# A change to a kernel

A Trainium2 kernel in raw Bass. Each change is traced through the code before it is run; then its result is given, and at the end why.

## The inputs

The reference program's inputs, by name, type and shape:

~~~text
L0_attn_x: float32 [1, 2048, 128]
L0_attn_Wk: float32 [128, 128]
L0_attn_Wv: float32 [128, 128]
L0_attn_Wr: float32 [128, 128]
L0_attn_Wo: float32 [128, 128]
L0_attn_time_decay: float32 [128]
L0_attn_time_first: float32 [128]
L0_attn_mix_k: float32 [1, 1, 128]
L0_attn_mix_v: float32 [1, 1, 128]
L0_attn_mix_r: float32 [1, 1, 128]
L0_ffn_router_w: float32 [128, 8]
L0_ffn_w1: float32 [8, 128, 512]
L0_ffn_b1: float32 [8, 512]
L0_ffn_w2: float32 [8, 128, 512]
L0_ffn_b2: float32 [8, 512]
L0_ffn_w3: float32 [8, 512, 128]
L0_ffn_b3: float32 [8, 128]
~~~

## The kernel

This version passes the check below. Parts that the changes do not touch are left out, as marked.

~~~python
import concourse.bass as bass
from concourse import mybir
from contextlib import ExitStack
def rwkv_time_mix_then_routed_moe(
    nc: bass.Bass,
    x_d: bass.AP,
    wkT_d: bass.AP,
    wvT_d: bass.AP,
    wrT_d: bass.AP,
    woT_d: bass.AP,
    cols_d: bass.AP,
    router_d: bass.AP,
# ... lines 13 to 17 left out
):
# ... lines 19 to 21 left out
    AXX = mybir.AxisListType.X
    P = 128
    T, C = x_d.shape
    E = router_d.shape[1]
    F = b1_d.shape[1]
    K = 2
    NT = T // P
    CT = 4
    CW = CT * P
    NC = T // CW
    NF = F // P
    WE = 3 * F
    NS = K * T // P + E - 1
    NSP = NS + NS % 2
    KN = K * NT
    EPS = 1e-5
    NEG = -1e38
    NB3 = E * C // P
# ... lines 40 to 42 left out
    bias_d = nc.dram_tensor("bias_rows", (3, 2, E * F), f32, kind="Internal").ap()
    with ExitStack() as ctx:
        def sb(name, shape, dt=f32):
            return ctx.enter_context(nc.sbuf_tensor(name, shape, dt))
        def sem(name):
            return ctx.enter_context(nc.semaphore(name))
        ident = sb("ident", [P, P])
        ones = sb("ones", [P, P])
        before = sb("before", [P, P])
        iota_f = sb("iota_f", [P, P])
        pair_id = sb("pair_id", [P, KN])
        sel_tmp = sb("sel_tmp", [P, P])
        sel = [sb(f"sel{i}", [P, P], f32r) for i in range(3)]
        cols = sb("cols", [C, 5])
        omix = sb("omix", [C, 3])
        wdec = sb("wdec", [C, 1])
        wdec_row = sb("wdec_row", [C, CW])
        wT = sb("wT", [C, 4, C])
        wcur = sb("wcur", [C, 3, C])
        wprev = sb("wprev", [C, 3, C])
        router = sb("router", [C, E])
        w_raw = sb("w_raw", [P, 2, WE])
        w_two = sb("w_two", [P, E * 2 * WE], f32r)
        b_raw = sb("b_raw", [P, 3, E * F // P])
        b_hi = sb("b_hi", [P, 3, E * F // P], f32r)
        b_lo = sb("b_lo", [P, 3, E * F // P], f32r)
        xs = sb("xs", [P, NT, C])
        stats = sb("stats", [P, 2 * NT, 6])
        mv = sb("mv", [P, 2 * NT, 2])
        vare = sb("vare", [P, 2 * NT])
        lnv = sb("lnv", [P, 2 * NT])
# ... lines 74 to 80 stand in the diff
        sca_i = sb("sca_i", [P, NSP], i32)
        gat_now = sb("gat_now", [P, 2], i32)
        sca_now = sb("sca_now", [P, 2], i32)
        psum = [ctx.enter_context(nc.psum_tensor(f"bank{i}", [P, 512], f32)) for i in range(8)]
        consts_ready = sem("consts_ready")
        pool_step = sem("pool_step")
        cols_in, proj_in, router_in, bias_in = sem("cols_in"), sem("proj_in"), sem("router_in"), sem("bias_in")
        x_in = [sem(f"x_in{c}") for c in range(NC)]
        wdec_exp, mix_ready, wscaled = sem("wdec_exp"), sem("mix_ready"), sem("wscaled")
        w_in = [sem("w_in0"), sem("w_in1")]
        whi_ready, wlo_ready = sem("whi_ready"), sem("wlo_ready")
        bhi_ready, blo_ready, bias_out, bias_back, bias_zero, bias_pad = (
            sem("bhi_ready"), sem("blo_ready"), sem("bias_out"), sem("bias_back"), sem("bias_zero"), sem("bias_pad"))
# ... lines 94 to 103 stand in the diff
        ea_ready, eb_ready, e1_ready, e2_ready = sem("ea_ready"), sem("eb_ready"), sem("e1_ready"), sem("e2_ready")
        pv_ready, num_ready, den_ready, n1_ready, n2_ready, n_ready, q1_ready, q_ready = (
            sem("pv_ready"), sem("num_ready"), sem("den_ready"), sem("n1_ready"), sem("n2_ready"),
            sem("n_ready"), sem("q1_ready"), sem("q_ready"))
# ... lines 108 to 115 stand in the diff
        gat_ready, sca_ready, pool_passed = sem("gat_ready"), sem("sca_ready"), sem("pool_passed")
        idx_ready, offs_ready = sem("idx_ready"), sem("offs_ready")
        rows_in = [sem("rows_in0"), sem("rows_in1")]
        rowsT_psum, xh_ready, xl_ready = sem("rowsT_psum"), sem("xh_ready"), sem("xl_ready")
        h1_psum, h2_psum, silu_ready, hid_ready = sem("h1_psum"), sem("h2_psum"), sem("silu_ready"), sem("hid_ready")
        hidT_psum, hh_ready, hl_ready = sem("hidT_psum"), sem("hh_ready"), sem("hl_ready")
        y_psum, y_ready = sem("y_psum"), sem("y_ready")
        y_out = [sem("y_out0"), sem("y_out1")]
        z_in = [sem(f"z_in{c}") for c in range(NC)]
        mixed, out_ready, out_stored = sem("mixed"), sem("out_ready"), sem("out_stored")
        def sp(name, shape, dt=f32):
            return phase.enter_context(nc.sbuf_tensor(name, shape, dt))
        with ExitStack() as phase:
            xn = sp("xn", [P, 2, CT, C])
# ... lines 130 to 142 stand in the diff
        late = ctx.enter_context(ExitStack())
        phase = late
        bias = sp("bias", [P, E * F], f32r)
        with ExitStack() as phase:
# ... lines 147 to 149 left out
            pr = sp("pr", [P, NT, E])
            cand = sp("cand", [P, NT, E])
            desc = sp("desc", [P, E])
            oh = [sp(f"oh{k}", [P, NT, E]) for k in range(K)]
            mask = sp("mask", [P, E, NT])
            tot = sp("tot", [P, E, NT])
            keep = sp("keep", [P, E, NT])
            incl = sp("incl", [P, E, NT])
            pos = sp("pos", [P, E, NT])
            tcount = sp("tcount", [P, E, NT])
# ... lines 160 to 162 left out
            red = sp("red", [P, NT])
# ... lines 164 to 174 left out
        with ExitStack() as phase:
# ... lines 176 to 179 left out
            hid = sp("hid", [P, 2, F])
            hh = sp("hh", [P, 2, F], f32r)
            hl = sp("hl", [P, 2, F], f32r)
# ... lines 183 to 193 stand in the diff
                    raw[:, 2 * F:].rearrange("p (b c) -> p b c", c=C))
        def split_blocks(e):
            at = e * 2 * WE
            up = w_two[:, at:at + 4 * F].rearrange("p (b h f) -> p h b f", h=2, f=F)
            down = w_two[:, at + 4 * F:at + 2 * WE].rearrange("p (b h c) -> p h b c", h=2, c=C)
            return (up[:, 0], up[:, 1]), (down[:, 0], down[:, 1])
        @block.sync
        def _(sp):
            sp.dma_start(cols[:], cols_d).then_inc(cols_in, 16)
            for c in range(NC):
                sp.dma_start(tiles(xs, c), x_d.rearrange("(n p) c -> p n c", p=P)[:, c * CT:(c + 1) * CT])\
                  .then_inc(x_in[c], 16)
                if c == 0:
                    for i, w in enumerate((wkT_d, wvT_d, wrT_d, woT_d)):
                        sp.dma_start(wT[:, i], w).then_inc(proj_in, 16)
            sp.dma_start(router[:], router_d).then_inc(router_in, 16)
            sp.dma_start(b_raw[:, 0], b1_d.rearrange("e (q f) -> (e q) f", q=P // E)).then_inc(bias_in, 16)
            sp.dma_start(b_raw[:, 1], b2_d.rearrange("e (q f) -> (e q) f", q=P // E)).then_inc(bias_in, 16)
            sp.dma_start(b_raw[:, 2, 0:NB3], b3_d.rearrange("e (q h) -> (e q) h", q=P // E))\
              .then_inc(bias_in, 16)
            for e in range(E):
                if e >= 2:
                    sp.wait_ge(wlo_ready, e - 1)
                sp.dma_start(w_raw[:, e % 2], wexp_d[:, e]).then_inc(w_in[e % 2], 16)
                if e == 1:
                    sp.wait_ge(bhi_ready, 1)
                    sp.wait_ge(blo_ready, 1)
                    for h, b in enumerate((b_hi, b_lo)):
                        part = b[:].bitcast(f32)
                        sp.dma_start(bias_d[0:2, h].rearrange("b (p f) -> p b f", p=P), part[:, 0:2]).then_inc(bias_out, 16)
                        sp.dma_start(bias_d[2, h, 0:E * C].rearrange("(p f) -> p f", p=P), part[:, 2, 0:NB3])\
                          .then_inc(bias_out, 16)
# ... lines 226 to 232 stand in the diff
            sp.wait_ge(bias_zero, 1)
            sp.dma_start(bias[0:6, :].bitcast(f32), bias_d.rearrange("b h f -> (b h) f"))\
              .then_inc(bias_back, 16)
            sp.wait_ge(y_out[0], 16 * ((NS + 1) // 2))
            sp.wait_ge(y_out[1], 16 * (NS // 2))
            for c in range(NC):
                for k in range(K):
                    sp.dma_start(zrow[:, k, c * CT:(c + 1) * CT],
                                 z_d[k * T + c * CW:k * T + (c + 1) * CW].rearrange("(n p) c -> p n c", p=P))\
                      .then_inc(z_in[c], 16)
            for c in range(NC):
                sp.wait_ge(out_ready, c + 1)
                sp.dma_start(out_d.rearrange("(n p) c -> p n c", p=P)[:, c * CT:(c + 1) * CT], tiles(xs, c))\
                  .then_inc(out_stored, 16)
            sp.wait_ge(out_stored, 16 * NC)
        @block.gpsimd
        def _(pool):
            g = nc.gpsimd
            g.memset(ident[:], 0.0).then_inc(pool_step, 1)
            g.memset(ones[:], 1.0).then_inc(pool_step, 1)
            pool.wait_ge(pool_step, 2)
            g.affine_select(out=ident[:], in_=ident[:], compare_op=ALU.not_equal, fill=1.0, base=0,
                            pattern=[[-1, P]], channel_multiplier=1).then_inc(pool_step, 1)
            g.affine_select(out=before[:], in_=ones[:], compare_op=ALU.is_gt, fill=0.0, base=0,
# ... lines 257 to 262 left out
            g.memset(xnT[:, 0:1], 0.0).then_inc(xnT_pad, 1)
            g.memset(mst[:, 0:1], NEG).then_inc(state_pad, 1)
# ... lines 265 to 267 left out
            for i in range(3):
                g.affine_select(out=sel_tmp[:], in_=ones[:], compare_op=ALU.is_ge, fill=0.0, base=-2 * i,
# ... lines 270 to 273 left out
                                pattern=[[0, P]], channel_multiplier=-1).then_inc(pool_step, 1)
                n += 1
                pool.wait_ge(pool_step, n)
# ... lines 277 to 307 stand in the diff
                    pool.sem_inc(pool_passed, 1)
                g.tensor_copy(gat_now[:, p:p + 1], gat_i[:, bass.ds(j, 1)]).then_inc(gat_ready, 1)
                pool.wait_ge(gat_ready, j + 1)
# ... lines 311 to 326 left out
            for c in range(NC):
                pool.wait_ge(xn2_out[c], 16)
# ... lines 329 to 339 left out
        def _(act):
            a = nc.scalar
            act.preload_act_table_set("natural_log_exp_and_others")
            act.wait_ge(cols_in, 16)
            a.activation(wdec[:], cols[:, 0:1], ACT.Exp).then_inc(wdec_exp, 1)
# ... lines 345 to 409 stand in the diff
                if not first:
                    act.wait_ge(h2_psum, j - 1)
                a.activation(xh[:, p], pe_rows[:, 0:P], ACT.Copy).then_inc(xh_ready, 1)
# ... lines 413 to 417 left out
            def hid_hi(j, p, first=False):
# ... lines 419 to 421 left out
                a.activation(hh[:, p], pe_hT[p][:], ACT.Copy).then_inc(hh_ready, 1)
# ... lines 423 to 440 left out
            hid_hi(NS - 2, (NS - 2) % 2)
            hid_hi(NS - 1, (NS - 1) % 2)
# ... lines 443 to 458 stand in the diff
                v.tensor_tensor(nwt[:, s], nwt[:, s], vare[:, s], ALU.mult).then_inc(newton, 1)
                dve.wait_ge(newton, 3 * n - 1)
# ... lines 461 to 466 stand in the diff
            v.tensor_scalar(wdec[:], wdec[:], -1.0, None, ALU.mult).then_inc(mix_ready, 1)
            v.memset(wdec_row[:], 0.0).then_inc(mix_ready, 1)
            dve.wait_ge(mix_ready, 3)
            v.tensor_scalar(wdec_row[:], wdec_row[:], wdec[:, 0:1], None, ALU.add).then_inc(mix_ready, 1)
            dve.wait_ge(proj_in, 64)
            for i in range(3):
# ... lines 473 to 557 stand in the diff
                ins.then_inc(route, 1)
# ... lines 559 to 567 stand in the diff
            step(v.memset(keep[:, :, 0:1], 0.0))
            dve.wait_ge(exp_ready, 1)
            step(v.tensor_reduce(red[:], pr[:], AXX, ALU.add))
            step(v.reciprocal(red[:], red[:]))
            step(v.tensor_tensor(pr[:], pr[:], over_e(red[:]), ALU.mult))
            for k in range(K):
                step(v.tensor_reduce(gates[:, k], pr[:], AXX, ALU.max))
                step(v.tensor_tensor(cand[:], pr[:], over_e(gates[:, k]), ALU.is_equal))
                step(v.tensor_tensor(cand[:], cand[:], desc[:].unsqueeze(1).broadcast_to([P, NT, E]), ALU.mult))
                step(v.tensor_reduce(red[:], cand[:], AXX, ALU.max))
                step(v.tensor_tensor(oh[k][:], cand[:], over_e(red[:]), ALU.is_equal))
                if k == 0:
                    step(v.scalar_tensor_tensor(pr[:], oh[0][:], -2.0, pr[:], ALU.mult, ALU.add))
            v.tensor_tensor(mask[:], oh[0][:].rearrange("p n e -> p e n"), oh[1][:].rearrange("p n e -> p e n"),
# ... lines 582 to 588 stand in the diff
            step(v.tensor_tensor(pos[:].rearrange(flat), ps_T2[:, 0:E * NT], pos[:].rearrange(flat), ALU.add))
            step(v.tensor_scalar(tcount[:], iota_f[:, 0:NT].unsqueeze(1).broadcast_to([P, E, NT]), float(P), None,
                                 ALU.mult))
            step(v.tensor_tensor(tcount[:], incl[:, :, NT - 1:NT].broadcast_to([P, E, NT]), tcount[:], ALU.is_gt))
            step(v.tensor_reduce(ntile[:], tcount[:], AXX, ALU.add))
            step(v.tensor_tensor_scan(tend[:], ones[:, 0:E], ntile[:], 0.0, ALU.mult, ALU.add))
            step(v.tensor_tensor(tbase[:], tend[:], ntile[:], ALU.subtract))
            step(v.scalar_tensor_tensor(pos[:], tbase[:].unsqueeze(2).broadcast_to([P, E, NT]), float(P), pos[:],
                                        ALU.mult, ALU.add))
            for k in range(K):
                step(v.tensor_tensor(cand[:], oh[k][:], pos[:].rearrange("p e n -> p n e"), ALU.mult))
                step(v.tensor_reduce(slot[:, k * NT:(k + 1) * NT], cand[:], AXX, ALU.add))
            step(v.tensor_copy(slot_i[:], slot[:]))
            step(v.tensor_scalar(lo_i[:], slot_i[:], P - 1, None, ALU.bitwise_and))
            step(v.tensor_scalar(hi_i[:], slot_i[:], P.bit_length() - 1, None, ALU.logical_shift_right))
            step(v.tensor_copy(lo_f[:], lo_i[:]))
            step(v.tensor_copy(hi_f[:], hi_i[:]))
            step(v.tensor_tensor(hi_oh[:], iota_f[:, 0:NSP].unsqueeze(1).broadcast_to([P, KN, NSP]),
                                 hi_f[:].unsqueeze(2).broadcast_to([P, KN, NSP]), ALU.is_equal))
            v.tensor_tensor(hi_id[:], hi_oh[:], pair_id[:].unsqueeze(2).broadcast_to([P, KN, NSP]), ALU.mult)\
# ... lines 609 to 629 left out
            def hidden(j, p, first=False):
# ... lines 631 to 634 left out
                v.tensor_tensor(hid[:, p], silu[:, p], pe_h2[p][:], ALU.mult).then_inc(hid_ready, 1)
            def hid_lo(j, p):
                dve.wait_ge(hh_ready, j + 1)
                v.tensor_tensor(hl[:, p], pe_hT[p][:], hh[:, p].bitcast(f32), ALU.subtract).then_inc(hl_ready, 1)
# ... lines 639 to 672 left out
            for c in range(NC):
                dve.wait_ge(z_in[c], 16 * K)
                for k in range(K):
                    for t in range(c * CT, (c + 1) * CT):
                        last = v.scalar_tensor_tensor(xs[:, t], zrow[:, k, t], gates[:, k, t:t + 1], xs[:, t],
                                                      ALU.mult, ALU.add)
                        last.then_inc(mixed, 1)
                    if k == 0:
                        dve.wait_ge(mixed, 2 * CT * c + CT)
                dve.wait_ge(mixed, 2 * CT * (c + 1))
                v.sem_inc(out_ready, 1)
        @block.tensor
# ... lines 685 to 712 stand in the diff
                    for t in range(CT):
# ... lines 714 to 736 stand in the diff
            for kn in range(KN):
                if kn % (KN // 4) == 0:
                    pe.wait_ge(onehot_lo, kn // (KN // 4) + 1)
                last = m.matmul(ps_L[:, 256:256 + NSP], onehot[:, kn], hi_id[:, kn], start=kn == 0, stop=kn == KN - 1)
            last.then_inc(idx_psum, 1)
            def expert_of(j):
                _, (e,) = nc.values_load_multi_w_load_instructions(
# ... lines 744 to 746 left out
            def rows_T(j, p, landed, first=False):
# ... lines 748 to 750 left out
                m.transpose(pe_rows[:, 0:P], rows[:, p], ident[:]).then_inc(rowsT_psum, 1)
            def up(j, p, first=False):
                e = expert_of(j)
                pe.wait_ge(xl_ready, j + 1)
                for h, (bank, done, free) in enumerate(((pe_h1, h1_psum, silu_ready), (pe_h2, h2_psum, hid_ready))):
                    if not first:
                        pe.wait_ge(free, j - 1)
                    hi, lo = (w_two[:, bass.ds(e * (2 * WE) + (2 * h + i) * F, F)] for i in range(2))
# ... lines 759 to 761 left out
                    m.matmul(bank[p][:], xl[:, p], hi, start=False, stop=True)\
                     .then_inc(done, 1)
            def hid_T(j, p, first=False):
# ... lines 765 to 767 left out
                for f in range(NF):
                    last = m.transpose(pe_hT[p][:, f * P:(f + 1) * P], hid[:, p, f * P:(f + 1) * P], ident[:])
                last.then_inc(hidT_psum, 1)
            def down(j, p, first=False):
# ... lines 772 to 775 left out
                for f in range(NF):
                    part = slice(f * P, (f + 1) * P)
# ... lines 778 to 780 left out
                last = m.matmul(pe_y[:, 0:C], sel[2][:], bias[:, bass.ds(e * C, C)], start=False, stop=True)
                last.then_inc(y_psum, 1)
            pe.wait_ge(offs_ready, 1)
            pe.wait_ge(whi_ready, E)
            pe.wait_ge(wlo_ready, E)
# ... lines 786 to 812 left out
def kernel(**inputs):
# ... lines 814 to 817 left out
    B, T, C = a["L0_attn_x"].shape
    E, H, F = a["L0_ffn_w1"].shape
    P = 128
# ... lines 821 to 845 left out
~~~

## The check

Each version is built for the chip and then run in the instruction-level simulator with its race detector on. The run must end, and the outputs must be finite and agree with the reference within bounds. A version can fail by a data race, a semaphore race, a deadlock, NaN or inf, wrong values, a read of memory that it has not written, or a refusal by the build. The simulator fills memory that was never written with NaN and refuses most reads of bytes that still belong to an earlier tile.

## Change 1, to the kernel above

~~~diff
--- before.py
+++ after.py
@@ -74,7 +74,7 @@
         rstd0 = sb("rstd0", [P, 2 * NT])
         nwt = sb("nwt", [P, 2 * NT])
         rstd = sb("rstd", [P, 2 * NT])
-        lg = sb("lg", [P, NT, E])
+        nmr = sb("nmr", [P, 2 * NT])
         gates = sb("gates", [P, K, NT])
         te_i = sb("te_i", [1, NSP], i32)
         gat_i = sb("gat_i", [P, NSP], i32)
@@ -94,10 +94,10 @@
         stats_ready, aggr_ready, vare_ready, lnv_ready, rstd0_ready, newton, rstd_ready = (
             sem("stats_ready"), sem("aggr_ready"), sem("vare_ready"), sem("lnv_ready"),
             sem("rstd0_ready"), sem("newton"), sem("rstd_ready"))
+        nmr_ready, qsum_ready = sem("nmr_ready"), sem("qsum_ready")
         xn_ready, xnT_psum, xnT_ready, xnT_pad = sem("xn_ready"), sem("xnT_psum"), sem("xnT_ready"), sem("xnT_pad")
         k_psum, v_psum, r_psum = sem("k_psum"), sem("v_psum"), sem("r_psum")
-        k_ready, v_ready, absr, expr, lnsig = sem("k_ready"), sem("v_ready"), sem("absr"), sem("expr"), sem("lnsig")
-        logsig_ready = sem("logsig_ready")
+        k_ready, v_ready, absr, er_ready = sem("k_ready"), sem("v_ready"), sem("absr"), sem("er_ready")
         state_pad, m_ready, a_ready, b_ready, d_ready, dmin_ready, dmax_ready = (
             sem("state_pad"), sem("m_ready"), sem("a_ready"), sem("b_ready"), sem("d_ready"),
             sem("dmin_ready"), sem("dmax_ready"))
@@ -108,8 +108,7 @@
         lnq_ready, scale_log, scale_ready, rwkv_ready = (
             sem("lnq_ready"), sem("scale_log"), sem("scale_ready"), sem("rwkv_ready"))
         o_psum, x2_ready, xn2_ready, xn2_out = sem("o_psum"), sem("x2_ready"), sem("xn2_ready"), [sem(f"xn2_out{c}") for c in range(NC)]
-        xn2T_psum, xn2T_ready, logits_psum, logits_ready = (
-            sem("xn2T_psum"), sem("xn2T_ready"), sem("logits_psum"), sem("logits_ready"))
+        xn2T_psum, xn2T_ready, logits_psum = sem("xn2T_psum"), sem("xn2T_ready"), sem("logits_psum")
         route, exp_ready, mask_ready, rank_psum, slot_ready, onehot_lo, onehot_hi, idx_psum = (
             sem("route"), sem("exp_ready"), sem("mask_ready"), sem("rank_psum"), sem("slot_ready"),
             sem("onehot_lo"), sem("onehot_hi"), sem("idx_psum"))
@@ -130,13 +129,12 @@
             xnT = sp("xnT", [C, 1 + T])
             kk = sp("kk", [C, 2, CW])
             vv = sp("vv", [C, 2, CW])
-            logsig = sp("logsig", [C, 2, CW])
-            rtmp = sp("rtmp", [C, CW])
+            er = sp("er", [C, 2, CW])
             mst = sp("mst", [C, 1 + T])
             num = sp("num", [C, 1 + T])
             den = sp("den", [C, 1 + T])
             ea, eb, e1, e2 = (sp(n, [C, CW]) for n in ("ea", "eb", "e1", "e2"))
-            pv, n1, q1, dd = (sp(n, [C, CW]) for n in ("pv", "n1", "q1", "dd"))
+            pv, n1, n2, q1, dd = (sp(n, [C, CW]) for n in ("pv", "n1", "n2", "q1", "dd"))
             rwkv = sp("rwkv", [C, CW])
             xn2 = sp("xn2", [P, 2, CT, C])
             xn2T = sp("xn2T", [C, CW])
@@ -183,11 +181,18 @@
             yrow = sp("yrow", [P, 2, C])
             zrow = sp("zrow", [P, K, NT, C])
         block = ctx.enter_context(nc.Block())
-        ps_T, ps_K, ps_V, ps_R, ps_O, ps_T2, ps_L, ps_X = psum
+        ps_T, ps_K, ps_V, ps_O, ps_T2, ps_L = psum[0:6]
+        ps_R = psum[6:8]
         pe_rows, pe_y = psum[0], psum[7]
         pe_h1, pe_h2, pe_hT = psum[1:3], psum[3:5], psum[5:7]
         def tiles(buf, c):
             return buf[:, c * CT:(c + 1) * CT]
+        def ln_tiles(g):
+            if g < 2:
+                return slice(CT, NT) if g else slice(0, CT)
+            return slice(NT + (g - 2) * CT, NT + (g - 1) * CT)
+        def ln_count(g):
+            return ln_tiles(g).stop
         def raw_blocks(e):
             raw = w_raw[:, e % 2]
             return (raw[:, 0:2 * F].rearrange("p (b f) -> p b f", f=F),
@@ -226,7 +231,7 @@
                         sp.dma_start(bias_d[2, h, E * C:].rearrange("(p f) -> p f", p=P), part[:, 2, NB3:])\
                           .then_inc(bias_out, 16)
             for c in range(NC):
-                sp.wait_ge(xn2_ready, CT * (c + 1))
+                sp.wait_ge(xn2_ready, c + 1)
                 sp.dma_start(xn2_d.rearrange("(n p) c -> p n c", p=P)[:, c * CT:(c + 1) * CT], xn2[:, c % 2])\
                   .then_inc(xn2_out[c], 16)
             sp.wait_ge(bias_out, 96)
@@ -277,31 +282,29 @@
             g.engine_nop().then_inc(consts_ready, 1)
             pool.wait_ge(bhi_ready, 1)
             g.tensor_tensor(b_lo[:], b_raw[:], b_hi[:].bitcast(f32), ALU.subtract).then_inc(blo_ready, 1)
-            for i in range(NC + 2):
-                c = i
-                if c < NC:
-                    pool.wait_ge(rstd_ready, 1 + 2 * max(c - 2, 0) + min(c, 2))
-                    if c >= 2:
-                        pool.wait_ge(xnT_psum, c - 1)
-                    for t in range(c * CT, (c + 1) * CT):
-                        g.tensor_scalar(xn[:, c % 2, t % CT], xs[:, t], mv[:, t, 0:1], rstd[:, t:t + 1],
-                                        ALU.subtract, ALU.mult).then_inc(xn_ready, 1)
-                c = i - 1
-                if 0 <= c < NC:
-                    t0 = c * CW
-                    pool.wait_ge(m_ready, c + 1)
-                    pool.wait_ge(k_ready, c + 1)
-                    if c:
-                        pool.wait_ge(den_ready, c)
-                    g.tensor_tensor(eb[:], kk[:, c % 2], mst[:, 1 + t0:1 + t0 + CW], ALU.subtract)\
-                     .then_inc(b_ready, 1)
-                    for e in range(2 * c, 2 * c + 2):
-                        pool.wait_ge(whi_ready, e + 1)
-                        for whole, (hi, lo) in zip(raw_blocks(e), split_blocks(e)):
-                            last = g.tensor_tensor(lo, whole, hi.bitcast(f32), ALU.subtract)
-                        last.then_inc(wlo_ready, 1)
+            def weights_lo(e):
+                pool.wait_ge(whi_ready, e + 1)
+                for whole, (hi, lo) in zip(raw_blocks(e), split_blocks(e)):
+                    last = g.tensor_tensor(lo, whole, hi.bitcast(f32), ALU.subtract)
+                last.then_inc(wlo_ready, 1)
+            def key_exponent(c):
+                pool.wait_ge(m_ready, c + 1)
+                g.tensor_tensor(eb[:], kk[:, c % 2], mst[:, 1 + c * CW:1 + (c + 1) * CW], ALU.subtract)\
+                 .then_inc(b_ready, 1)
+                pool.wait_ge(eb_ready, c + 1)
+                pool.wait_ge(v_ready, c + 1)
+                g.tensor_tensor(pv[:], eb[:], vv[:, c % 2], ALU.mult).then_inc(pv_ready, 1)
+            key_exponent(0)
+            for c in range(NC):
+                pool.wait_ge(n1_ready, c + 1)
+                g.tensor_tensor(n1[:], n1[:], n2[:], ALU.add).then_inc(n_ready, 1)
+                if c + 1 < NC:
+                    key_exponent(c + 1)
+                weights_lo(c)
             pool.wait_ge(rwkv_ready, NC)
             g.memset(bias[:].bitcast(f32), 0.0).then_inc(bias_zero, 1)
+            for e in range(NC, E):
+                weights_lo(e)
             def gather(j, p, waits=True):
                 if waits:
                     pool.wait_ge(rowsT_psum, j - 1)
@@ -345,65 +348,94 @@
             act.wait_ge(bias_in, 48)
             act.wait_ge(bias_pad, 1)
             a.activation(b_hi[:], b_raw[:], ACT.Copy).then_inc(bhi_ready, 1)
-            def inverse_root_guess(c, n):
+            def inverse_root_guess(g):
+                s, n = ln_tiles(g), g + 1
                 act.wait_ge(vare_ready, n)
-                a.activation(lnv[:, c * CT:(c + 1) * CT], vare[:, c * CT:(c + 1) * CT], ACT.Ln)\
-                 .then_inc(lnv_ready, 1)
+                a.activation(lnv[:, s], vare[:, s], ACT.Ln).then_inc(lnv_ready, 1)
                 act.wait_ge(lnv_ready, n)
-                a.activation(rstd0[:, c * CT:(c + 1) * CT], lnv[:, c * CT:(c + 1) * CT], ACT.Exp, scale=-0.5)\
-                 .then_inc(rstd0_ready, 1)
-            n_ln = 0
-            for i in range(NC + 2):
-                c = i
+                a.activation(rstd0[:, s], lnv[:, s], ACT.Exp, scale=-0.5).then_inc(rstd0_ready, 1)
+            def token_rows(c):
+                act.wait_ge(nmr_ready, 1 + (c > 0))
+                if c >= 2:
+                    act.wait_ge(xnT_psum, c - 1)
+                for t in range(c * CT, (c + 1) * CT):
+                    last = a.activation(xn[:, c % 2, t % CT], xs[:, t], ACT.Identity, bias=nmr[:, t:t + 1],
+                                        scale=rstd[:, t:t + 1])
+                last.then_inc(xn_ready, 1)
+                act.wait_ge(xnT_psum, c + 1)
+                a.activation(xnT[:, 1 + c * CW:1 + (c + 1) * CW], ps_T[:], ACT.Copy).then_inc(xnT_ready, 1)
+            def projections(c):
+                act.wait_ge(k_psum, c + 1)
+                if c >= 2:
+                    act.wait_ge(rwkv_ready, c - 1)
+                a.activation(kk[:, c % 2], ps_K[:], ACT.Copy).then_inc(k_ready, 1)
+                act.wait_ge(v_psum, c + 1)
+                a.activation(vv[:, c % 2], ps_V[:], ACT.Copy).then_inc(v_ready, 1)
+                act.wait_ge(r_psum, c + 1)
+                a.activation(er[:, c % 2], ps_R[c % 2][:], ACT.Abs).then_inc(absr, 1)
+                act.wait_ge(absr, c + 1)
+                a.activation(er[:, c % 2], er[:, c % 2], ACT.Exp, scale=-1.0).then_inc(er_ready, 1)
+            def weights_hi(e):
+                act.wait_ge(w_in[e % 2], 16 * (e // 2 + 1))
+                for whole, (hi, _) in zip(raw_blocks(e), split_blocks(e)):
+                    last = a.activation(hi, whole, ACT.Copy)
+                last.then_inc(whi_ready, 1)
+            def exponentials(c):
+                act.wait_ge(dmin_ready, c + 1)
+                a.activation(e2[:], e2[:], ACT.Exp).then_inc(e2_ready, 1)
+                act.wait_ge(dmax_ready, c + 1)
+                a.activation(e1[:], e1[:], ACT.Exp, scale=-1.0).then_inc(e1_ready, 1)
+                act.wait_ge(b_ready, c + 1)
+                a.activation(eb[:], eb[:], ACT.Exp).then_inc(eb_ready, 1)
+            def decay_exponential(c):
+                act.wait_ge(a_ready, c + 1)
+                a.activation(ea[:], ea[:], ACT.Exp).then_inc(ea_ready, 1)
+            inverse_root_guess(0)
+            token_rows(0)
+            projections(0)
+            exponentials(0)
+            decay_exponential(0)
+            inverse_root_guess(1)
+            for c in range(1, NC):
+                token_rows(c)
+                if c == 1:
+                    projections(1)
+            for c in range(NC + 1):
+                if c >= 1:
+                    inverse_root_guess(1 + c)
                 if c < NC:
-                    n_ln += 1
-                    inverse_root_guess(c, n_ln)
-                    act.wait_ge(xnT_psum, c + 1)
-                    a.activation(xnT[:, 1 + c * CW:1 + (c + 1) * CW], ps_T[:], ACT.Copy).then_inc(xnT_ready, 1)
-                    act.wait_ge(k_psum, c + 1)
-                    if c >= 2:
-                        act.wait_ge(rwkv_ready, c - 1)
-                    a.activation(kk[:, c % 2], ps_K[:], ACT.Copy).then_inc(k_ready, 1)
-                    act.wait_ge(v_psum, c + 1)
-                    a.activation(vv[:, c % 2], ps_V[:], ACT.Copy).then_inc(v_ready, 1)
-                    act.wait_ge(r_psum, c + 1)
-                    if c:
-                        act.wait_ge(logsig_ready, c)
-                    a.activation(rtmp[:], ps_R[:], ACT.Abs).then_inc(absr, 1)
-                    act.wait_ge(absr, c + 1)
-                    a.activation(rtmp[:], rtmp[:], ACT.Exp, scale=-1.0).then_inc(expr, 1)
-                    act.wait_ge(expr, c + 1)
-                    act.wait_ge(consts_ready, 1)
-                    a.activation(rtmp[:], rtmp[:], ACT.Ln, bias=ones[:, 0:1]).then_inc(lnsig, 1)
-                c = i - 1
-                if 0 <= c < NC:
-                    act.wait_ge(a_ready, c + 1)
-                    a.activation(ea[:], ea[:], ACT.Exp).then_inc(ea_ready, 1)
-                    act.wait_ge(b_ready, c + 1)
-                    a.activation(eb[:], eb[:], ACT.Exp).then_inc(eb_ready, 1)
-                    act.wait_ge(dmin_ready, c + 1)
-                    a.activation(e2[:], e2[:], ACT.Exp).then_inc(e2_ready, 1)
-                    act.wait_ge(dmax_ready, c + 1)
-                    a.activation(e1[:], e1[:], ACT.Exp, scale=-1.0).then_inc(e1_ready, 1)
-                    for e in range(2 * c, 2 * c + 2):
-                        act.wait_ge(w_in[e % 2], 16 * (e // 2 + 1))
-                        for whole, (hi, _) in zip(raw_blocks(e), split_blocks(e)):
-                            last = a.activation(hi, whole, ACT.Copy)
-                        last.then_inc(whi_ready, 1)
                     act.wait_ge(q_ready, c + 1)
                     a.activation(q1[:], q1[:], ACT.Ln).then_inc(lnq_ready, 1)
+                if c >= 1:
+                    act.wait_ge(nmr_ready, 2 + c)
+                    if c >= 3:
+                        act.wait_ge(xn2_out[c - 3], 16)
+                        act.wait_ge(xn2T_psum, c - 2)
+                    for t in range((c - 1) * CT, c * CT):
+                        last = a.activation(xn2[:, (c - 1) % 2, t % CT], xs[:, t], ACT.Identity,
+                                            bias=nmr[:, NT + t:NT + t + 1], scale=rstd[:, NT + t:NT + t + 1])
+                    last.then_inc(xn2_ready, 1)
+                if c + 1 < NC:
+                    exponentials(c + 1)
+                if c < NC:
                     act.wait_ge(scale_log, c + 1)
-                    a.activation(q1[:], q1[:], ACT.Exp, scale=-1.0).then_inc(scale_ready, 1)
-                c = i - 2
-                if 0 <= c:
-                    n_ln += 1
-                    inverse_root_guess(NC + c, n_ln)
-                    act.wait_ge(xn2T_psum, c + 1)
-                    if c:
-                        act.wait_ge(logits_psum, c)
+                    a.activation(q1[:], q1[:], ACT.Exp).then_inc(scale_ready, 1)
+                if c + 1 < NC:
+                    decay_exponential(c + 1)
+                if c >= 1:
+                    act.wait_ge(xn2T_psum, c)
+                    if c >= 2:
+                        act.wait_ge(logits_psum, c - 1)
                     a.activation(xn2T[:], ps_T2[:], ACT.Copy).then_inc(xn2T_ready, 1)
+                if c + 2 < NC:
+                    projections(c + 2)
+                if c < NC:
+                    weights_hi(c)
+            for e in range(NC, E - 1):
+                weights_hi(e)
             act.wait_ge(route, 2)
             a.activation(pr[:], pr[:], ACT.Exp).then_inc(exp_ready, 1)
+            weights_hi(E - 1)
             act.preload_act_table_set("silu_and_others")
             def x_hi(j, p, first=False):
                 act.wait_ge(rowsT_psum, j + 1)
@@ -443,16 +475,17 @@
         @block.vector
         def _(dve):
             v = nc.vector
-            counts = {}
-            def root(c, n):
-                s = slice(c * CT, (c + 1) * CT)
-                for t in range(c * CT, (c + 1) * CT):
+            def statistics(g):
+                s, n = ln_tiles(g), ln_count(g)
+                for t in range(s.start, s.stop):
                     v.bn_stats(stats[:, t], xs[:, t % NT]).then_inc(stats_ready, 1)
-                dve.wait_ge(stats_ready, CT * n)
-                for t in range(c * CT, (c + 1) * CT):
+                dve.wait_ge(stats_ready, n)
+                for t in range(s.start, s.stop):
                     v.bn_aggr(mv[:, t], stats[:, t]).then_inc(aggr_ready, 1)
-                dve.wait_ge(aggr_ready, CT * n)
+                dve.wait_ge(aggr_ready, n)
                 v.tensor_scalar(vare[:, s], mv[:, s, 1], EPS, None, ALU.add).then_inc(vare_ready, 1)
+            def newton_step(g):
+                s, n = ln_tiles(g), g + 1
                 dve.wait_ge(rstd0_ready, n)
                 v.tensor_tensor(nwt[:, s], rstd0[:, s], rstd0[:, s], ALU.mult).then_inc(newton, 1)
                 dve.wait_ge(newton, 3 * n - 2)
@@ -461,6 +494,9 @@
                 v.tensor_scalar(nwt[:, s], nwt[:, s], -0.5, 1.5, ALU.mult, ALU.add).then_inc(newton, 1)
                 dve.wait_ge(newton, 3 * n)
                 v.tensor_tensor(rstd[:, s], rstd0[:, s], nwt[:, s], ALU.mult).then_inc(rstd_ready, 1)
+                dve.wait_ge(rstd_ready, n)
+                v.scalar_tensor_tensor(nmr[:, s], mv[:, s, 0], -1.0, rstd[:, s], ALU.mult, ALU.mult)\
+                 .then_inc(nmr_ready, 1)
             dve.wait_ge(cols_in, 16)
             v.tensor_scalar(omix[:], cols[:, 2:5], -1.0, 1.0, ALU.mult, ALU.add).then_inc(mix_ready, 1)
             dve.wait_ge(wdec_exp, 1)
@@ -473,85 +509,82 @@
                 v.tensor_scalar(wcur[:, i], wT[:, i], cols[:, 2 + i:3 + i], None, ALU.mult).then_inc(wscaled, 1)
                 v.tensor_scalar(wprev[:, i], wT[:, i], omix[:, i:i + 1], None, ALU.mult).then_inc(wscaled, 1)
             v.memset(b_raw[:, 2, NB3:], 0.0).then_inc(bias_pad, 1)
-            n_ln = 0
-            for i in range(NC + 2):
-                c = i
-                if c < NC:
-                    dve.wait_ge(x_in[c], 16)
-                    n_ln += 1
-                    root(c, n_ln)
-                    dve.wait_ge(lnsig, c + 1)
-                    if c >= 2:
-                        dve.wait_ge(scale_log, c - 1)
-                    v.scalar_tensor_tensor(logsig[:, c % 2], ps_R[:], 0.0, rtmp[:], ALU.min, ALU.subtract)\
-                     .then_inc(logsig_ready, 1)
-                c = i - 1
-                if 0 <= c < NC:
-                    t0 = c * CW
-                    now, prev = slice(1 + t0, 1 + t0 + CW), slice(t0, t0 + CW)
-                    k_c, v_c = kk[:, c % 2], vv[:, c % 2]
+            def state_exponents(c, part):
+                t0 = c * CW
+                now, prev = slice(1 + t0, 1 + t0 + CW), slice(t0, t0 + CW)
+                if part == 0:
                     if c == 0:
                         dve.wait_ge(state_pad, 3)
                         dve.wait_ge(mix_ready, 4)
                     dve.wait_ge(k_ready, c + 1)
-                    v.tensor_tensor_scan(mst[:, now], wdec_row[:], k_c, mst[:, t0:t0 + 1], ALU.add, ALU.max)\
+                    v.tensor_tensor_scan(mst[:, now], wdec_row[:], kk[:, c % 2], mst[:, t0:t0 + 1], ALU.add, ALU.max)\
                      .then_inc(m_ready, 1)
                     dve.wait_ge(m_ready, c + 1)
-                    v.scalar_tensor_tensor(ea[:], mst[:, prev], wdec[:, 0:1], mst[:, now], ALU.add, ALU.subtract)\
-                     .then_inc(a_ready, 1)
-                    v.scalar_tensor_tensor(dd[:], k_c, cols[:, 1:2], mst[:, prev], ALU.add, ALU.subtract)\
+                    v.scalar_tensor_tensor(dd[:], kk[:, c % 2], cols[:, 1:2], mst[:, prev], ALU.add, ALU.subtract)\
                      .then_inc(d_ready, 1)
                     dve.wait_ge(d_ready, c + 1)
                     v.tensor_scalar(e2[:], dd[:], 0.0, None, ALU.min).then_inc(dmin_ready, 1)
                     v.tensor_scalar(e1[:], dd[:], 0.0, None, ALU.max).then_inc(dmax_ready, 1)
+                else:
+                    v.scalar_tensor_tensor(ea[:], mst[:, prev], wdec[:, 0:1], mst[:, now], ALU.add, ALU.subtract)\
+                     .then_inc(a_ready, 1)
+            for c in range(NC):
+                dve.wait_ge(x_in[c], 16)
+                if c == 0:
+                    statistics(0)
+                    newton_step(0)
+            statistics(1)
+            state_exponents(0, 0)
+            state_exponents(0, 1)
+            newton_step(1)
+            for c in range(NC + 1):
+                if c < NC:
+                    t0 = c * CW
+                    now, prev = slice(1 + t0, 1 + t0 + CW), slice(t0, t0 + CW)
+                    dve.wait_ge(ea_ready, c + 1)
                     dve.wait_ge(eb_ready, c + 1)
-                    dve.wait_ge(v_ready, c + 1)
-                    v.tensor_tensor(pv[:], eb[:], v_c, ALU.mult).then_inc(pv_ready, 1)
-                    dve.wait_ge(ea_ready, c + 1)
                     v.tensor_tensor_scan(den[:, now], ea[:], eb[:], den[:, t0:t0 + 1], ALU.mult, ALU.add)\
                      .then_inc(den_ready, 1)
+                if c >= 1:
+                    dve.wait_ge(o_psum, c)
+                    v.tensor_tensor(tiles(xs, c - 1), ps_O[:].rearrange("p (t c) -> p t c", c=C), tiles(xs, c - 1),
+                                    ALU.add).then_inc(x2_ready, 1)
+                if c < NC:
                     dve.wait_ge(pv_ready, c + 1)
                     v.tensor_tensor_scan(num[:, now], ea[:], pv[:], num[:, t0:t0 + 1], ALU.mult, ALU.add)\
                      .then_inc(num_ready, 1)
+                if c >= 1:
+                    dve.wait_ge(x2_ready, c)
+                    statistics(1 + c)
+                if c < NC:
                     dve.wait_ge(e1_ready, c + 1)
                     dve.wait_ge(den_ready, c + 1)
                     v.tensor_tensor(q1[:], e1[:], den[:, prev], ALU.mult).then_inc(q1_ready, 1)
                     dve.wait_ge(e2_ready, c + 1)
-                    v.tensor_tensor(dd[:], e2[:], v_c, ALU.mult).then_inc(n2_ready, 1)
+                    v.tensor_tensor(n2[:], e2[:], vv[:, c % 2], ALU.mult).then_inc(n2_ready, 1)
                     dve.wait_ge(q1_ready, c + 1)
-                    v.tensor_tensor(q1[:], q1[:], e2[:], ALU.add).then_inc(q_ready, 1)
+                    v.tensor_tensor(q1[:], e2[:], q1[:], ALU.add).then_inc(qsum_ready, 1)
                     dve.wait_ge(num_ready, c + 1)
                     v.tensor_tensor(n1[:], e1[:], num[:, prev], ALU.mult).then_inc(n1_ready, 1)
-                    dve.wait_ge(n2_ready, c + 1)
-                    dve.wait_ge(n1_ready, c + 1)
-                    v.tensor_tensor(n1[:], n1[:], dd[:], ALU.add).then_inc(n_ready, 1)
+                    dve.wait_ge(er_ready, c + 1)
+                    dve.wait_ge(qsum_ready, c + 1)
+                    v.scalar_tensor_tensor(q1[:], er[:, c % 2], 1.0, q1[:], ALU.add, ALU.mult).then_inc(q_ready, 1)
+                if c >= 1:
+                    newton_step(1 + c)
+                if c + 1 < NC:
+                    state_exponents(c + 1, 0)
+                if c < NC:
                     dve.wait_ge(lnq_ready, c + 1)
-                    dve.wait_ge(logsig_ready, c + 1)
-                    v.tensor_tensor(q1[:], q1[:], logsig[:, c % 2], ALU.subtract).then_inc(scale_log, 1)
+                    v.scalar_tensor_tensor(q1[:], ps_R[c % 2][:], 0.0, q1[:], ALU.min, ALU.subtract)\
+                     .then_inc(scale_log, 1)
+                if c + 1 < NC:
+                    state_exponents(c + 1, 1)
+                if c < NC:
                     dve.wait_ge(scale_ready, c + 1)
                     dve.wait_ge(n_ready, c + 1)
                     if c:
                         dve.wait_ge(o_psum, c)
                     v.tensor_tensor(rwkv[:], n1[:], q1[:], ALU.mult).then_inc(rwkv_ready, 1)
-                c = i - 2
-                if 0 <= c:
-                    dve.wait_ge(o_psum, c + 1)
-                    v.tensor_tensor(tiles(xs, c), ps_O[:].rearrange("p (t c) -> p t c", c=C), tiles(xs, c), ALU.add)\
-                     .then_inc(x2_ready, 1)
-                    dve.wait_ge(x2_ready, c + 1)
-                    n_ln += 1
-                    root(NC + c, n_ln)
-                    dve.wait_ge(rstd_ready, n_ln)
-                    if c >= 2:
-                        dve.wait_ge(xn2_out[c - 2], 16)
-                        dve.wait_ge(xn2T_psum, c - 1)
-                    for t in range(c * CT, (c + 1) * CT):
-                        v.tensor_scalar(xn2[:, c % 2, t % CT], xs[:, t], mv[:, NT + t, 0:1],
-                                        rstd[:, NT + t:NT + t + 1], ALU.subtract, ALU.mult).then_inc(xn2_ready, 1)
-                    dve.wait_ge(logits_psum, c + 1)
-                    v.tensor_copy(lg[:, c * CT:(c + 1) * CT],
-                                  ps_L[:, c * CT * E:(c + 1) * CT * E].rearrange("p (t e) -> p t e", e=E))\
-                     .then_inc(logits_ready, 1)
             n = [0]
             def step(ins):
                 n[0] += 1
@@ -559,9 +592,10 @@
                 dve.wait_ge(route, n[0])
             def over_e(t):
                 return t.unsqueeze(2).broadcast_to([P, NT, E])
-            dve.wait_ge(logits_ready, NC)
-            step(v.tensor_reduce(red[:], lg[:], AXX, ALU.max))
-            step(v.tensor_tensor(pr[:], lg[:], over_e(red[:]), ALU.subtract))
+            logits = ps_L[:, 0:NT * E].rearrange("p (n e) -> p n e", e=E)
+            dve.wait_ge(logits_psum, NC)
+            step(v.tensor_reduce(red[:], logits, AXX, ALU.max))
+            step(v.tensor_tensor(pr[:], logits, over_e(red[:]), ALU.subtract))
             v.memset(keep[:], 1.0).then_inc(route, 1)
             n[0] += 1
             step(v.tensor_scalar(desc[:], iota_f[:, 0:E], -1.0, float(E), ALU.mult, ALU.add))
@@ -582,7 +616,7 @@
                             ALU.add).then_inc(mask_ready, 1)
             dve.wait_ge(rank_psum, 1)
             flat = "p e n -> p (e n)"
-            step(v.tensor_copy(tot[:].rearrange(flat), ps_X[:, 0:E * NT]))
+            step(v.tensor_copy(tot[:].rearrange(flat), ps_K[:, 0:E * NT]))
             step(v.tensor_tensor_scan(incl[:].rearrange(flat), keep[:].rearrange(flat), tot[:].rearrange(flat),
                                       0.0, ALU.mult, ALU.add))
             step(v.tensor_tensor(pos[:], incl[:], tot[:], ALU.subtract))
@@ -685,28 +719,49 @@
         def _(pe):
             m = nc.tensor
             pe.wait_ge(consts_ready, 1)
-            for i in range(NC + 2):
-                c = i
+            def rows_to_channels(c):
+                pe.wait_ge(xn_ready, c + 1)
+                if c:
+                    pe.wait_ge(xnT_ready, c)
+                for t in range(CT):
+                    last = m.transpose(ps_T[:, t * P:(t + 1) * P], xn[:, c % 2, t], ident[:])
+                last.then_inc(xnT_psum, 1)
+            def project(c):
+                pe.wait_ge(xnT_ready, c + 1)
+                if c == 0:
+                    pe.wait_ge(wscaled, 6)
+                    pe.wait_ge(xnT_pad, 1)
+                for w, (bank, done, free, n) in enumerate(((ps_K, k_psum, k_ready, c), (ps_V, v_psum, v_ready, c),
+                                                           (ps_R[c % 2], r_psum, scale_log, c - 1))):
+                    if n >= 1:
+                        pe.wait_ge(free, n)
+                    m.matmul(bank[:], wcur[:, w], xnT[:, 1 + c * CW:1 + (c + 1) * CW], start=True, stop=False)
+                    m.matmul(bank[:], wprev[:, w], xnT[:, c * CW:(c + 1) * CW], start=False, stop=True)\
+                     .then_inc(done, 1)
+            rows_to_channels(0)
+            project(0)
+            for c in range(1, NC):
+                rows_to_channels(c)
+                if c == 1:
+                    project(1)
+            for c in range(NC + 1):
+                if c >= 1:
+                    pe.wait_ge(xn2_ready, c)
+                    if c >= 2:
+                        pe.wait_ge(xn2T_ready, c - 1)
+                    for t in range(CT):
+                        last = m.transpose(ps_T2[:, t * P:(t + 1) * P], xn2[:, (c - 1) % 2, t], ident[:])
+                    last.then_inc(xn2T_psum, 1)
+                    pe.wait_ge(xn2T_ready, c)
+                    if c == 1:
+                        pe.wait_ge(router_in, 16)
+                    for t in range(CT):
+                        n = ((c - 1) * CT + t) * E
+                        last = m.matmul(ps_L[:, n:n + E], xn2T[:, t * P:(t + 1) * P], router[:], start=True, stop=True)
+                    last.then_inc(logits_psum, 1)
+                if c + 2 < NC:
+                    project(c + 2)
                 if c < NC:
-                    pe.wait_ge(xn_ready, CT * (c + 1))
-                    if c:
-                        pe.wait_ge(xnT_ready, c)
-                    for t in range(CT):
-                        last = m.transpose(ps_T[:, t * P:(t + 1) * P], xn[:, c % 2, t], ident[:])
-                    last.then_inc(xnT_psum, 1)
-                    pe.wait_ge(xnT_ready, c + 1)
-                    if c == 0:
-                        pe.wait_ge(wscaled, 6)
-                        pe.wait_ge(xnT_pad, 1)
-                    for w, (bank, done, free) in enumerate(((ps_K, k_psum, k_ready), (ps_V, v_psum, v_ready),
-                                                            (ps_R, r_psum, logsig_ready))):
-                        if c:
-                            pe.wait_ge(free, c)
-                        m.matmul(bank[:], wcur[:, w], xnT[:, 1 + c * CW:1 + (c + 1) * CW], start=True, stop=False)
-                        m.matmul(bank[:], wprev[:, w], xnT[:, c * CW:(c + 1) * CW], start=False, stop=True)\
-                         .then_inc(done, 1)
-                c = i - 2
-                if 0 <= c:
                     pe.wait_ge(rwkv_ready, c + 1)
                     if c:
                         pe.wait_ge(x2_ready, c)
@@ -714,23 +769,8 @@
                         last = m.matmul(ps_O[:, t * C:(t + 1) * C], rwkv[:, t * P:(t + 1) * P], wT[:, 3],
                                         start=True, stop=True)
                     last.then_inc(o_psum, 1)
-                    pe.wait_ge(xn2_ready, CT * (c + 1))
-                    if c:
-                        pe.wait_ge(xn2T_ready, c)
-                    for t in range(CT):
-                        last = m.transpose(ps_T2[:, t * P:(t + 1) * P], xn2[:, c % 2, t], ident[:])
-                    last.then_inc(xn2T_psum, 1)
-                    pe.wait_ge(xn2T_ready, c + 1)
-                    if c == 0:
-                        pe.wait_ge(router_in, 16)
-                    else:
-                        pe.wait_ge(logits_ready, c)
-                    for t in range(CT):
-                        n = (c * CT + t) * E
-                        last = m.matmul(ps_L[:, n:n + E], xn2T[:, t * P:(t + 1) * P], router[:], start=True, stop=True)
-                    last.then_inc(logits_psum, 1)
             pe.wait_ge(mask_ready, 1)
-            m.matmul(ps_X[:, 0:E * NT], ones[:], mask[:].rearrange("p e n -> p (e n)"), start=True, stop=True)
+            m.matmul(ps_K[:, 0:E * NT], ones[:], mask[:].rearrange("p e n -> p (e n)"), start=True, stop=True)
             m.matmul(ps_T2[:, 0:E * NT], before[:], mask[:].rearrange("p e n -> p (e n)"), start=True, stop=True)\
              .then_inc(rank_psum, 1)
             pe.wait_ge(onehot_hi, 1)
~~~

### Trace

1. Hunks in order:
- `lg` goes, `nmr` [P, 2*NT] comes.
- `nmr_ready`, `qsum_ready`, `er_ready` are added; `expr`, `lnsig`, `logsig_ready`, `logits_ready` go.
- `logsig` and `rtmp` become `er` [C, 2, CW]; `n2` is added.
- Banks: T, K, V, O, T2, L are 0 to 5, and `ps_R` is 6 and 7.
- `ln_tiles`/`ln_count` are added.
- Sync: `xn2_ready` is awaited as c+1.
- Pool: takes over `pv` and the `n1` add; one `weights_lo` per trip, the rest after `rwkv_ready`.
- ACT: makes `xn` and `xn2`; one `weights_hi` per trip, the rest after the loop.
- DVE: `statistics`, `newton_step`, `state_exponents`, new q chain, logits read from PSUM.
- PE: `project` is two chunks ahead; rank counts move from `ps_X` to `ps_K`.

2. Sizes. The old loops ran `for e in range(2 * c, 2 * c + 2)` for c < NC, and PE waits `whi_ready, E`, so E = 2*NC. `hid` [P, 2, F] is written from a whole bank of 512, so F = 512 and `w_two` takes E*2*1536*4 = 12288*E bytes per partition. `P // E` in the bias rearranges wants E to divide 128. E = 16 would need 196608 bytes for `w_two` alone plus 12288 for `w_raw`, which together fill the usable 208 KiB before `xs`. The new branches `c + 2 < NC` and `c >= 3` have work only for NC above 2. NC = 4, E = 8, NT = 16 fits.

3. Layernorm counts. g=0 covers tiles 0..3, g=1 covers 4..15, g=2 covers 16..19, g=5 covers 28..31. `stats_ready` waits are 4, 16, 20, ..., 32, equal to the running number of `bn_stats`. `newton` gets three per group, with waits 3n-2, 3n-1, 3n. ACT reads `nmr` for xn2 at trip c after `nmr_ready, 2 + c`, which is group g = 1 + c. The formula is (x - mean)*rstd = x*rstd + (-mean*rstd), matching Identity with bias and scale. No mismatch.

4. First chunk. ACT: `inverse_root_guess(0)`, `token_rows(0)`, `projections(0)`, `exponentials(0)`. Does the last wait on something behind ACT? It needs `dmin_ready` 1, `dmax_ready` 1 and `b_ready` 1. DVE reaches `state_exponents(0, 0)` after all `x_in` and `statistics(1)`, without ACT beyond `k_ready` 1. Pool's `key_exponent(0)` needs `m_ready` 1. Then `a_ready` 1 follows on DVE. These progress.

5. Can pool's `eb` for chunk c+1 overwrite a live one? It writes after `n1_ready, c + 1`; before n1 DVE waited `den_ready` and `num_ready` c+1, so both scans have completed. `pv` is covered by the same chain. `n2` is rewritten only after DVE passed `n_ready, c + 1` ahead of `rwkv`. `kk`/`vv` slots of chunk 2 wait `rwkv_ready` 1. All ordered.

6. PE against DVE on R banks. `project(2)` writes `ps_R[0]` after `scale_log` 1, the increment of DVE's read of chunk 0; `project(3)` waits `scale_log` 2. DVE's `scale_log` of chunk c precedes its need for `o_psum` of that chunk, so PE's `project(c + 2)` does not block the output matmul behind it. `er[:, 0]` for chunk 2 is written after ACT passed `rwkv_ready, 1`. Closed by that wait.

7. Where are the splits of the weights, and who waits for them? The sync stream runs in order:
`for e in range(E): if e >= 2: sp.wait_ge(wlo_ready, e - 1)`.
Only after this whole loop comes `sp.wait_ge(xn2_ready, c + 1)` and the store that increments `xn2_out[c]`. Thus the first xn2 store needs the e = 7 load to be issued, hence `wlo_ready` >= 6, hence `weights_lo(0)` to `weights_lo(5)`.

8. Pool produces `weights_lo(0..3)` inside its loop. `weights_lo(4)` stands after `pool.wait_ge(rwkv_ready, NC)`. ACT produces `weights_hi(0..3)` at the end of trips 0..3, and `weights_hi(4..6)` in `for e in range(NC, E - 1)` after the c loop.

9. ACT's reuse guard: `if c >= 3: act.wait_ge(xn2_out[c - 3], 16)`. At trip 3 this is `xn2_out[0]`, before `exponentials`, before `scale_ready` of chunk 3 and before `weights_hi(3)`. Values then: ACT has finished `weights_hi(0), (1), (2)`, so `whi_ready` = 3 and `wlo_ready` reaches at most 3.

10. Sync at that moment: e = 4 asks for 3 and passes; e = 5 asks for `wlo_ready` 4 and stops. Sync therefore cannot reach the xn2 stores. `wlo_ready` 4 needs `whi_ready` 4, which is ACT's `weights_hi(3)`, behind ACT's wait on `xn2_out[0]`. The cycle is ACT → sync store 0 → `wlo_ready` 4 → `whi_ready` 4 → ACT.

11. Could another line break it? `xn2_out[0]` is incremented only by the sync store shown; `wlo_ready` only by `weights_lo`. Even with `weights_hi(3)` done, e = 6 would need `weights_lo(4)`, behind `rwkv_ready` 4, which needs `scale_ready` 4 from ACT after the same wait. In the old text the guard was on DVE, `dve.wait_ge(xn2_out[c - 2], 16)` at i = 4, while ACT and pool had already split experts 0..5 by i = 3, two per trip; that closed then and does not now.

12. Does ACT really reach trip 3? Trips 0 to 2: `exponentials(c + 1)` needs DVE's `state_exponents(c + 1, 0)`, which in trips 1 and 2 needs `rstd0_ready` given at the head of ACT's trip. xn2 transposes need `xn2_ready` 1 and 2, issued without a store wait. `o_psum` 3 comes from PE trip 2, after `rwkv_ready` 3. Trip 3 gets `vare_ready` 5, `q_ready` 4 and `nmr_ready` 5, then meets the guard.

13. Remaining places. `ps_K` for rank counts is written after `mask_ready`, long after the K reads. Logits: DVE reads bank 5 after `logits_psum, NC`, and PE rewrites columns from 256 only after the one-hot chain. `pr` is written before `route` 2, which ACT awaits. No earlier fault is visible.

14. Weighing: the only failure found is the wait cycle among ACT, sync and pool, which holds on every schedule once NC is 4. The forecast is that the run will stop with ACT at `xn2_out[0]` and sync at `wlo_ready` 4.

Verdict before the run: it deadlocks (chance of passing: 4 in 100).

### Result

The version deadlocked.

~~~text
DeadlockException: Deadlock detected!
simulate(): machine quiescent with 16 timeline(s) still parked — deadlock:
  core 0 I-1308: parked on SemWait { wait: SyncWait { sync_type: semaphore, id: 168, ant_name: Some("xn2_ready"), wait_mode: sem_ge_imm, wait_value: Some(3), wait_reg: None }, receive_overhead_ns: 12 }
  core 0 I-186: parked on SemWait { wait: SyncWait { sync_type: semaphore, id: 115, ant_name: Some("whi_ready"), wait_mode: sem_ge_imm, wait_value: Some(4), wait_reg: None }, receive_overhead_ns: 35 }
  core 0 I-516: parked on SemWait { wait: SyncWait { sync_type: semaphore, id: 169, ant_name: Some("xn2_out0"), wait_mode: sem_ge_imm, wait_value: Some(16), wait_reg: None }, receive_overhead_ns: 4 }
  core 0 I-82: parked on SemWait { wait: SyncWait { sync_type: semaphore, id: 116, ant_name: Some("wlo_ready"), wait_mode: sem_ge_imm, wait_value: Some(4), wait_reg: None }, receive_overhead_ns: 0 }
[cut]
~~~

## Trying a fix

Steps 9 to 11 found this: ACT parks on `xn2_out0` at 16, sync on `wlo_ready` 4, Pool on `whi_ready` 4; the output also has PE on `xn2_ready` 3. The stores must issue between weight loads: store 0 before load 5, store 1 before load 6. Moving splits alone leaves expert 4 unsolved.

~~~diff
--- before.py
+++ after.py
@@ -231,8 +231,9 @@
                         sp.dma_start(bias_d[2, h, E * C:].rearrange("(p f) -> p f", p=P), part[:, 2, NB3:])\
                           .then_inc(bias_out, 16)
-            for c in range(NC):
-                sp.wait_ge(xn2_ready, c + 1)
-                sp.dma_start(xn2_d.rearrange("(n p) c -> p n c", p=P)[:, c * CT:(c + 1) * CT], xn2[:, c % 2])\
-                  .then_inc(xn2_out[c], 16)
+                if e >= E - NC:
+                    c = e - (E - NC)
+                    sp.wait_ge(xn2_ready, c + 1)
+                    sp.dma_start(xn2_d.rearrange("(n p) c -> p n c", p=P)[:, c * CT:(c + 1) * CT], xn2[:, c % 2])\
+                      .then_inc(xn2_out[c], 16)
             sp.wait_ge(bias_out, 96)
             sp.wait_ge(bias_zero, 1)
~~~

With NC = 4 and E = 8, store 0 follows load 4, which needs only `wlo_ready` 3 from trip 2. Store 1 follows load 5, whose `wlo_ready` 4 comes from trip 3, before ACT's trip 4 asks for `xn2_out[1]`. Stores 2 and 3 guard nothing in that loop. All four are still issued once. The remaining risk is a race in the later phases that the deadlock hid, since their lines are partly left out. Chance of passing: 85 in 100.

The patched version passed the check.

The run confirms that the wait cycle is gone and that no race showed behind it; the patched version was not run on a chip. The patch cures the fault and keeps the whole change. Loads 5 to 7 now also stand behind `xn2_ready` 1 to 3. "must issue between weight loads" is too strong: another queue could carry the stores. "Moving splits alone" fails if only `weights_hi(3)` moves; moving `weights_lo(4)` and later splits too was not tried.

## Why change 1 failed

The deciding rule comes from the code: no queue passes a wait while an increment that its count still needs stands behind that same wait, directly or through other queues. Before the change the reuse guard stood on DVE, while ACT and Pool split two experts per trip without passing it, so the weight loads could end first. The Trainium skill's page "Debugging Trainium Hangs" lists unsatisfiable semaphore waits as a cause of hangs, so a chip would hang too; not run.

The trace in hindsight. The forecast was right, and steps 9 and 10 decided it. The second closure of step 11 holds by the code; no run isolates it, and in the patched version both stores that ACT waits for stand before the loads that would close it.

Step 2 is false where E = 16 "together fill the usable 208 KiB before `xs`": 196608 + 12288 = 208896 bytes, 204 KiB, leaving 4096. The conclusion that E = 16 does not fit still holds, since the eight [P, P] tensors take those 4096 bytes and `wdec_row` needs 2048 more. Step 9 lists "before `exponentials`", but at c = 3 `if c + 1 < NC` skips it, so nothing of that name waits there.

The parked values fit NC = 4 and rule out a larger NC: there Pool at c = 3 would enter `key_exponent(4)` first, whose `eb_ready` 5 stands on ACT behind the same guard, so Pool would not be parked on `whi_ready` 4. NC = 3 would give the same four values and is excluded by step 2's point that E = 2*NC divides 128. Step 13's one-hot chain rested partly on left-out lines.

To carry over. When a change spreads producer work over later loop trips, or moves a buffer-reuse wait to another engine, recheck every in-order queue that issues both loads and stores: list what each store stands behind, and test whether the engine waiting for that store still owes one of those increments, itself or through another queue that waits on it.
